# A change to a kernel

A Trainium2 kernel in raw Bass. Each change is traced through the code before it is run; then its result is given, and at the end why.

## The inputs

From the reference program:

~~~python
kernel_name = 'mk_gps_d1_gnn_r32_85af66'
~~~

The reference program's inputs, by name, type and shape:

~~~text
x: float32 [3125, 256]
src: int32 [50000]
dst: int32 [50000]
L0_gnn_W1: float32 [256, 128]
L0_gnn_b1: float32 [128]
L0_gnn_W2: float32 [128, 256]
L0_gnn_b2: float32 [256]
L0_mix_t: float32 [4]
L0_mix_w_qkv: float32 [256, 384]
L0_mix_mem_kv: float32 [2, 4, 32, 4]
L0_mix_w_out: float32 [128, 256]
L0_mix_b_out: float32 [256]
L0_mix_g_out: float32 [256]
L0_mix_g_pre: float32 [256]
L0_ffn_router_w: float32 [8, 256]
L0_ffn_w1: float32 [8, 256, 256]
L0_ffn_b1: float32 [8, 256]
L0_ffn_w2: float32 [8, 256, 256]
L0_ffn_b2: float32 [8, 256]
~~~

## The kernel

This version passes the check below. Parts that the changes do not touch are left out, as marked.

~~~python
from contextlib import ExitStack
import concourse.bass as bass
from concourse import mybir
ALU = mybir.AluOpType
ACT = mybir.ActivationFunctionType
AX = mybir.AxisListType
F32 = mybir.dt.float32
BF16 = mybir.dt.bfloat16
F16 = mybir.dt.float16
F32R = mybir.dt.float32r
I32 = mybir.dt.int32
P = 128
NODES, DIM, HID, EDGES = 3125, 256, 128, 50000
HEADS, HEAD_DIM, MEM = 4, 32, 4
EXPERTS = 8
W = 5
PT = 125
C = 5
SLOTS = C * W
# ... lines 20 to 24 left out
CH = STEPS // P
KEYS = SLOTS * W
NO_NODE = 4000
NO_KEY = 1000.0
UNIT = 8
# ... lines 30 to 48 stand in the diff
    def __init__(self, eng, sem):
        self.eng, self.sem, self.n, self.base = eng, sem, 0, 0
    def did(self, ins):
        ins.then_inc(self.sem, 1)
        self.n += 1
    def wait(self):
        self.eng.wait_ge(self.sem, self.base + self.n)
# ... lines 56 to 60 left out
def gps_layer(nc, x, src, dst, gnn_w1, gnn_b1, gnn_w2, gnn_b2, w_qkv, mem_kv, w_out, b_out, g_out,
              g_pre, router_w, moe_w1, moe_b1, moe_w2, moe_b2, out):
    ctx = ExitStack()
    with ctx:
        def sb(name, shape, dt, scope=ctx):
            return scope.enter_context(nc.sbuf_tensor(name, shape, dt))
        def sem(name):
            return ctx.enter_context(nc.semaphore(name))
        psA, psB, psC, psD = (ctx.enter_context(nc.psum_tensor(f"ps{n}", [P, 1024], F32)) for n in "ABCD")
        ident = sb("ident", [P, P], F32)
        ident_row = sb("ident_row", [P, P], F32)
# ... lines 72 to 87 left out
        stats = sb("stats", [P, SLOTS, 6], F32)
        mv = sb("mv", [P, SLOTS, 2], F32)
        rstd = sb("rstd", [P, SLOTS], F32)
        small = sb("small", [P, 4, SLOTS], F32)
# ... lines 92 to 98 stand in the diff
        HOT_BYTES = 2 * UNIT * 2 * P * 2
        HS2_BYTES = SLOTS * 2 * HID * 2
        COUNTS_AT = SUMS_BYTES + HS2_BYTES + HOT_BYTES + 2 * 2 * HID * 4
        with ExitStack() as st:
            used = 0
            def early(name, shape, dt):
                nonlocal used
                size = {F32: 4, I32: 4, F16: 2, BF16: 2}[dt]
                for n in shape[1:]:
                    size *= n
                used += size
                return sb(name, shape, dt, st)
# ... lines 111 to 123 left out
            prev_w = early("prev_w", [P, TCH], I32)
            w_of_s = early("w_of_s", [P, CH], F32)
# ... lines 126 to 132 stand in the diff
            wcat = early("wcat", [P, 2, HID + QKV], F32)
# ... lines 134 to 142 left out
            qred = early("qred", [P, SLOTS * HEADS], F32)
            ctx_sb = early("ctx_sb", [P, P + 1], F32)
            ctx_m = early("ctx_m", [P, P], F32)
# ... lines 146 to 152 stand in the diff
            up_to(SUMS_BYTES, "hs2")
# ... lines 154 to 176 left out
        with ExitStack() as st:
# ... lines 178 to 181 left out
            hs2 = sb("hs2", [P, SLOTS, 2, HID], F16, st)
            hot = sb("hot", [P, 2, UNIT // PAIR, 2, P, PAIR], BF16, st)
            sum_both = sb("sum_both", [P, 2, 2 * HID], F32, st)
# ... lines 185 to 198 stand in the diff
            member = sb("member", [P, W, EXPERTS], BF16, st)
# ... lines 200 to 208 left out
            pick = sb("pick", [P, 2, W, EXPERTS], F32, st)
            picked = sb("picked", [P, 2, W, EXPERTS], F32, st)
            place_of = sb("place_of", [P, W, EXPERTS], F32, st)
            place_f = sb("place_f", [P, 2, W], F32, st)
            place = sb("place", [P, 2, SLOTS], I32, st)
# ... lines 214 to 220 left out
            past_n = sb("past_n", [1, MOE_TILES, EXPERTS], F32, st)
            tile_e = sb("tile_e", [1, MOE_TILES], F32, st)
            tile_n = sb("tile_n", [1, MOE_TILES], F32, st)
# ... lines 224 to 238 stand in the diff
            g_sb = sb("g_sb", [P, 2, 2, SLOT], F32, st)
            h_hi = sb("h_hi", [P, 2, 2, SLOT], F32R, st)
            h_lo = sb("h_lo", [P, 2, 2, SLOT], F32R, st)
            y = sb("y", [P, 3, 2, DIM], F32, st)
        pads = sem("pads")
# ... lines 244 to 247 left out
        in_w1, in_w2 = sem("in_w1"), sem("in_w2")
        vector_done = sem("vector_done")
# ... lines 250 to 288 left out
        acc_mixed = sem("acc_mixed")
# ... lines 290 to 293 left out
        summed = sem("summed")
# ... lines 295 to 298 left out
        tok_ok = sem("tok_ok")
# ... lines 300 to 302 left out
        w_hi_ok = sem("w_hi_ok")
        w_lo_ok = sem("w_lo_ok")
# ... lines 305 to 313 left out
        members_ok = sem("members_ok")
        weights_in_row = sem("weights_in_row")
        rank_in = sem("rank_in")
        place_ok = sem("place_ok")
        total_in = sem("total_in")
        table_ok = sem("table_ok")
        spread = sem("spread")
        tok_transposed = sem("tok_transposed")
        slots_in = [sem(f"slots_in{b}") for b in range(X_BUFS)]
# ... lines 323 to 338 stand in the diff
        hs_high_ok = sem("hs_high_ok")
# ... lines 340 to 345 left out
        second_sums_ok = sem("second_sums_ok")
# ... lines 347 to 353 stand in the diff
        TOKEN_PARTS = ((0, 0, W, psA[:, 0:W * P]), (1, 0, 3, psA[:, W * P:8 * P]), (1, 3, W, psC[:, DIM:2 * DIM]))
        LOGITS, RANKS, TOTAL = psC[0:PT, 512:512 + W * EXPERTS], psC[0:PT, 576:576 + W * EXPERTS], psC[0:1, 640:640 + EXPERTS]
# ... lines 356 to 359 left out
        acc_v = acc[:, :, :].rearrange("p (c m) f -> p c (m f)", m=W)
# ... lines 361 to 366 left out
        def sum_place(k, g):
            return sum_both[:, (SG * k + g) % 2, 0:HID * len(SUM_GROUPS[g])]
        @block.sync
        def _(sp):
# ... lines 371 to 377 stand in the diff
                sp.dma_start(e_sb[n_last:n_last + 1, TCH - 1, 0:tail], e[(full + n_last) * P:EDGES].rearrange("(p e) -> p e", p=1)).then_inc(in_edges, 16)
            ends = dst[0:(EDGES // P) * P].rearrange("(t e) -> t e", e=P)[:, P - 1:P]
            sp.dma_start(prev_dst[1:P, 0:1], ends[0:P - 1, :], allow_slow_non_contiguous=True).then_inc(in_edges, 16)
# ... lines 381 to 384 left out
            for lo, hi in ((0, 112), (112, PT)):
                sp.dma_start(acc_v[lo:hi], x_v[lo:hi]).then_inc(in_x, 16)
            loads = [
# ... lines 388 to 394 left out
                (b2_all[:, :], gnn_b2.rearrange("(a f) -> a f", a=1).to_broadcast([P, DIM])),
                (bout_all[:, :], b_out.rearrange("(a f) -> a f", a=1).to_broadcast([P, DIM])),
                (gout_all[:, :], g_out.rearrange("(a f) -> a f", a=1).to_broadcast([P, DIM])),
# ... lines 398 to 419 stand in the diff
                sp.wait_ge(kept_ok[k], 16)
# ... lines 421 to 465 stand in the diff
            pool.iota(iota_s[:, :], [[1, STEPS]], base=0, channel_multiplier=0, **kw).then_inc(consts, 1)
            pool.iota(t_of16[:, :], [[P, TCH]], base=0, channel_multiplier=1, **kw).then_inc(consts, 1)
            pool.iota(s_of[:, :], [[P, CH]], base=0, channel_multiplier=1, **kw).then_inc(consts, 1)
            pool.iota(ident_row[:, :], [[1, P]], base=0, channel_multiplier=0, **kw).then_inc(consts, 1)
            pool.iota(ident_col[:, :], [[0, 1]], base=0, channel_multiplier=1, **kw).then_inc(consts, 1)
            pool.iota(iota_j[:, :, :], [[1, P], [0, PAIR]], base=0, channel_multiplier=0, **kw).then_inc(consts, 1)
            pool.memset(ones16[:, :], 1.0).then_inc(consts, 1)
# ... lines 473 to 497 stand in the diff
        @block.vector
        def _(v):
# ... lines 500 to 505 left out
            v.tensor_scalar(ident[:], ident_row[:], ident_col[:], None, ALU.is_equal).then_inc(ident_ok, 1)
# ... lines 507 to 532 left out
            v.scalar_tensor_tensor(r_in[:], outside[:], NO_KEY, psB[:], ALU.mult, ALU.add).then_inc(q_used, 1)
            v.wait_ge(q_spread, 3)
            v.scalar_tensor_tensor(key, outside[:].rearrange("p (g s) -> p g s", s=PAIR), NO_KEY,
                                   psC[:].rearrange("p (g s) -> p g s", s=PAIR), ALU.mult, ALU.add).then_inc(q_used, 1)
# ... lines 537 to 671 left out
            def hs_low(c, n):
                v.wait_ge(hs_high_ok, n + 1)
                v.scalar_tensor_tensor(hs2[0:PT, bass.ds(W * c, W), 1, :], hs[0:PT, bass.ds(W * c, W), :], scale[0:PT, 0:1],
                                       hs2[0:PT, bass.ds(W * c, W), 0, :], ALU.mult, ALU.subtract).then_inc(hs_low_ok, 1)
            v.wait_ge(attention_pe, 2)
            kv_ = qkv[0:PT, :, HID:2 * HID]
            for c in range(C):
                kc = kv_[:, W * c:W * c + W, :]
                v.tensor_tensor(kc, kc, psA[0:PT, 256:256 + HID].unsqueeze(1).to_broadcast([PT, W, HID]), ALU.subtract).then_inc(k_sub, 1)
            v.nop().then_inc(attention_dve, 1)
            v.tensor_copy(memvT[:, 0:P], psB[0:MEM, 256:256 + P]).then_inc(attention_dve, 1)
            st.did(v.tensor_copy(memkT[:], psB[0:MEM, 0:P]))
            st.wait()
            v.tensor_tensor(memkT[:], memkT[:], psA[0:MEM, 256:256 + HID], ALU.subtract).then_inc(attention_dve, 1)
# ... lines 686 to 702 left out
            v.tensor_copy(ctxT[:], psB[:, 0:P]).then_inc(attention_dve, 1)
# ... lines 704 to 712 stand in the diff
                v.wait_ge(attended, g + 1)
                v.tensor_tensor(mix[0:PT, n0:n0 + tiles, :], (psC, psB)[g % 2][0:PT, 0:DIM * tiles].rearrange("p (t f) -> p t f", f=DIM),
                                bout_all[0:PT, :].unsqueeze(1).to_broadcast([PT, tiles, DIM]), ALU.add).then_inc(attended_ok, 1)
# ... lines 716 to 724 left out
            v.wait_ge(projected_h_ok, SLOTS)
            st.wait()
            def sums_add(nth, g):
                v.wait_ge(sums_out, SG * nth + g + 1)
                to = sum_place(nth, g).rearrange("p (d f) -> p d f", f=HID)
                v.tensor_tensor(to, sum_parts(g)[:, :, 0, :], to, ALU.add).then_inc(sums_added, 1)
            def sums_low(chunk, nth, g):
                v.wait_ge(sums_high_ok, SG * nth + g + 1)
                v.scalar_tensor_tensor(sum_part(1, chunk, g), sum_place(nth, g), 1.0 / P, sum_part(0, chunk, g),
                                       ALU.mult, ALU.subtract).then_inc(sums_low_ok, 1)
            for layer in range(2):
                if layer == 0:
                    due = {UNITS // 2 - 1: 0, UNITS - 3: 1}
                    for k in range(CH):
# ... lines 739 to 750 left out
                        if k == CH - 1:
# ... lines 752 to 756 left out
                            sums_low(k, k, SG - 1)
                        else:
                            sums_low(k, k, SG - 2)
# ... lines 760 to 765 stand in the diff
                post_v = post[0:PT, :].rearrange("p (d f) -> p d f", d=W)
                if layer == 0:
                    for c in range(C):
# ... lines 769 to 778 left out
                        v.scalar_tensor_tensor(hs[0:PT, bass.ds(W * c, W), :], post_v, 0.0, dv, ALU.max, ALU.mult).then_inc(hs_ok, 1)
# ... lines 780 to 787 left out
            v.wait_ge(consts, CONSTS + 1)
# ... lines 789 to 798 stand in the diff
                st.did(v.tensor_copy(logit[0:PT], LOGITS.rearrange("p (n e) -> p n e", e=EXPERTS)))
                st.wait()
                for d in range(W):
                    st.did(v.max(top[0:PT, d, :], logit[0:PT, d, :]))
                st.wait()
                for d in range(W):
                    st.did(v.max_index(topi[0:PT, d, :], top[0:PT, d, :], logit[0:PT, d, :]))
                v.tensor_tensor(gap[0:PT], top[0:PT, :, 1], top[0:PT, :, 0], ALU.subtract).then_inc(logit_ok, 1)
                st.wait()
                for j in range(2):
                    st.did(v.tensor_tensor(pick[0:PT, j], ident_row[0:PT, 0:EXPERTS].unsqueeze(1).to_broadcast([PT, W, EXPERTS]),
                                           topi[0:PT, :, j:j + 1].to_broadcast([PT, W, EXPERTS]), ALU.is_equal))
                st.wait()
                v.tensor_tensor(member[0:PT], pick[0:PT, 0], pick[0:PT, 1], ALU.add).then_inc(member_ok, 1)
                v.wait_ge(prob_exp, c + 1)
                st.did(v.tensor_scalar(gap[0:PT], odds[0:PT], 1.0, None, ALU.add))
                st.wait()
                st.did(v.reciprocal(share[0:PT, 0], gap[0:PT]))
                st.wait()
# ... lines 818 to 825 stand in the diff
                                       region_at[0:PT].unsqueeze(1).to_broadcast([PT, W, EXPERTS]), ALU.add))
                st.did(v.tensor_reduce(members[0:PT], member[0:PT].rearrange("p n e -> p e n"), AX.X, ALU.add))
                st.wait()
                v.tensor_tensor(passed[0:PT], passed[0:PT], members[0:PT], ALU.add).then_inc(members_ok, 1)
                st.did(v.tensor_tensor(picked[0:PT], pick[0:PT], place_of[0:PT].unsqueeze(1).to_broadcast([PT, 2, W, EXPERTS]), ALU.mult))
                st.wait()
                st.did(v.tensor_reduce(place_f[0:PT], picked[0:PT], AX.X, ALU.add))
                st.wait()
                v.tensor_copy(place[0:PT, :, W * c:W * c + W], place_f[0:PT]).then_inc(place_ok, 1)
# ... lines 835 to 841 stand in the diff
                for d in NODE_ORDER:
# ... lines 843 to 848 left out
                for d in range(W):
# ... lines 850 to 880 stand in the diff
            st.did(v.tensor_copy(tiles_i[:], tiles_f[:]))
# ... lines 882 to 894 left out
            v.tensor_scalar(tab_e[:], tile_e[:], EXPERTS - 1.0, None, ALU.min).then_inc(table_ok, 1)
# ... lines 896 to 902 left out
            v.tensor_scalar(tab_r[:], tile_at_r[:], float(EXPERTS * REGION), None, ALU.min).then_inc(table_ok, 1)
            v.wait_ge(table_ok, 2)
            for t in range(-2, MOE_TILES):
                if t + 2 < MOE_TILES:
                    n = t + 2
                    v.wait_ge(slots_high_ok, n + 1)
                    if n >= 2:
                        v.wait_ge(upped, 2 * n - 2)
                    v.tensor_tensor(xT_lo[:, n % 2], psA[:, 512 * (n % 2):512 * (n % 2) + 512].rearrange("p (k s) -> p k s", k=2),
                                    xT_hi[:, n % 2].bitcast(F32), ALU.subtract).then_inc(slots_low_ok, 1)
# ... lines 913 to 920 stand in the diff
                    v.wait_ge(hidden_high_ok, n + 1)
# ... lines 922 to 931 stand in the diff
            for q, ps in ((q_wt, psA), (q_r, psB), (q_key, psC), (q_b, psD)):
# ... lines 933 to 1048 left out
            def add_sum(buf, i, nth):
                g, a, d = SUM_LIST[i]
                first, last = d == SUM_GROUPS[g][0], d == SUM_GROUPS[g][-1]
# ... lines 1052 to 1070 left out
            for layer in range(2):
                if layer == 0:
# ... lines 1073 to 1083 left out
                    pe.wait_ge(sums_low_ok, SG * CH)
# ... lines 1085 to 1087 left out
                else:
# ... lines 1089 to 1094 left out
                    pe.wait_ge(sums_low_ok, SG * (2 * CH - 1))
            def merge_transposed(c):
                if c:
                    pe.wait_ge(second_sums_ok, 2 * c)
                for d in range(W):
# ... lines 1100 to 1102 left out
                    for k in SECOND_ORDER:
                        if k == SECOND_ORDER[-1] and c == 0 and d == 0:
                            pe.wait_ge(sums_low_ok, SG * 2 * CH)
# ... lines 1106 to 1109 left out
            def times_w2(c):
# ... lines 1111 to 1114 left out
                    pe.wait_ge(token_full_ok, 3 * (c - 1))
                for d in NODE_ORDER:
# ... lines 1117 to 1136 stand in the diff
                m.then_inc(logit_in, 1)
            def ranks(c):
                pe.wait_ge(member_ok, c + 1)
                pe.matmul(RANKS, before[0:PT, 0:PT], member[0:PT, :, :].rearrange("p n e -> p (n e)"), start=True, stop=False, skip_group_check=True)
                if c:
                    pe.wait_ge(members_ok, c)
                    pe.matmul(RANKS.rearrange("p (n e) -> p n e", e=EXPERTS), all_ones[0:PT, 0:PT], passed[0:PT, :].unsqueeze(1).to_broadcast([PT, W, EXPERTS]),
                              start=False, stop=False, skip_group_check=True)
                for d in range(W - 1):
                    m = pe.matmul(RANKS[:, EXPERTS * (d + 1):].rearrange("p (n e) -> p n e", e=EXPERTS), all_ones[0:PT, 0:PT],
                                  member[0:PT, d:d + 1, :].to_broadcast([PT, W - 1 - d, EXPERTS]), start=False, stop=d == W - 2, skip_group_check=True)
                m.then_inc(rank_in, 1)
# ... lines 1149 to 1170 stand in the diff
            def expert_of(n):
                return pe.value_load(tab_e[0:1, n:n + 1], min_val=0, max_val=EXPERTS - 1)
            for t in range(-2, MOE_TILES):
                if t + 2 < MOE_TILES:
                    n = t + 2
                    pe.wait_ge(slots_in[n % X_BUFS], 16 * (n // X_BUFS + 1))
                    if n >= 2:
                        pe.wait_ge(slots_low_ok, n - 1)
                    for q in range(2):
                        for k in range(2):
                            at = 512 * (n % 2) + SLOT * k + P * q
                            m = pe.transpose(psA[:, at:at + P], xs[:, n % X_BUFS, q, P * k:P * k + P], ident[:, :])
# ... lines 1183 to 1189 stand in the diff
                        if n:
# ... lines 1191 to 1197 stand in the diff
                    e = expert_of(t)
                    pe.wait_ge(hidden_low_ok, t + 1)
                    if t >= 2:
# ... lines 1201 to 1211 stand in the diff
            sa = Steps(act, scalar_done)
# ... lines 1213 to 1217 left out
            def xn_copy(n):
# ... lines 1219 to 1221 left out
                act.copy(xnT[:, n % 2, :, :], psB[:, 512 * (n % 2):512 * (n % 2) + 256].rearrange("p (k q) -> p k q", k=2)[:, :, 0:PT]).then_inc(xn_transposed_ok, 1)
            def q_exponential(c):
                act.wait_ge(q_sub, c + 1)
# ... lines 1225 to 1232 stand in the diff
                act.wait_ge(built, 2 * unit + 2)
                act.copy(counts[:, k % BUFFERS, UNIT * u:UNIT * u + UNIT, :].rearrange("p (h s) j -> p h (s j)", h=2),
                         (psA, psD)[unit % 2][:, :].rearrange("p (h x) -> p h x", h=2)[:, :, 0:GROUP * KEYS]).then_inc(counts_ok, 1)
            xn_copy(0)
            for n in range(SLOTS):
# ... lines 1238 to 1240 left out
                act.copy(hs[0:PT, n, :], psC[0:PT, 512 * (n % 2):512 * (n % 2) + HID]).then_inc(projected_h_ok, 1)
# ... lines 1242 to 1257 left out
            def hs_high(layer):
                act.wait_ge(scale_ok, layer + 1)
                with act.Fori(0, C) as c:
                    act.activation(hs2[0:PT, bass.ds(W * c, W), 0, :], hs[0:PT, bass.ds(W * c, W), :], ACT.Copy, scale=scale[0:PT, 0:1]).then_inc(hs_high_ok, 1)
# ... lines 1262 to 1267 left out
            for g, (n0, tiles) in enumerate(TILE_GROUPS):
# ... lines 1269 to 1271 left out
                act.copy(qT[:, g % 2, 0:PT * tiles], psD[:, 512 * (g % 2):512 * (g % 2) + PT * tiles]).then_inc(q_transposed_ok, 1)
# ... lines 1273 to 1276 left out
            sa.wait()
# ... lines 1278 to 1280 left out
            for layer in range(2):
                def sums_high(chunk, nth, g):
                    if SG * nth + g >= 2:
                        act.wait_ge(sums_low_ok, SG * nth + g - 1)
                    act.wait_ge(summed, SG * nth + g + 1)
                    act.copy(sum_place(nth, g).rearrange("p (d f) -> p d f", f=HID), sum_parts(g)[:, :, 1, :]).then_inc(sums_out, 1)
                    act.wait_ge(sums_added, SG * nth + g + 1)
                    act.activation(sum_part(0, chunk, g), sum_place(nth, g), ACT.Copy, scale=1.0 / P).then_inc(sums_high_ok, 1)
                if layer == 0:
                    due = {UNITS // 2 - 1: 0, UNITS - 3: 1}
                    for k in range(CH):
# ... lines 1292 to 1295 left out
                        for g in range(SG - 1 if k < CH - 1 else 0, SG):
# ... lines 1297 to 1302 stand in the diff
                            sums_high(k, CH + i, g)
            def agg_copy(c):
                act.wait_ge(merged, C + c + 1)
                act.wait_ge(second_in, c + 1)
                act.copy(aggT[:, 0:4, 0:PT], psD[:, 0:4 * PT].rearrange("p (d q) -> p d q", d=4)).then_inc(second_sums_ok, 1)
                act.copy(aggT[:, 4, 0:PT], psD[:, 512:512 + PT]).then_inc(second_sums_ok, 1)
# ... lines 1309 to 1311 left out
            def token_copies(c):
                act.wait_ge(tok_transposed, c + 1)
                if c:
                    act.wait_ge(logit_in, c)
# ... lines 1316 to 1345 stand in the diff
                    act.wait_ge(slots_transposed, n + 1)
# ... lines 1347 to 1357 stand in the diff
                    for h in range(2):
                        act.wait_ge(upped, 2 * n + h + 1)
                        act.activation(g_sb[:, n % 2, h, :], psB[:, 512 * h:512 * h + SLOT], ACT.Gelu,
                                       bias=bias_now[:, n % 2, h:h + 1]).then_inc(hidden_ok, 1)
                    act.wait_ge(hidden_ok, 2 * n + 2)
                    act.copy(h_hi[:, n % 2], g_sb[:, n % 2]).then_inc(hidden_high_ok, 1)
# ... lines 1364 to 1384 left out
~~~

## The check

Each version is built for the chip and then run in the instruction-level simulator with its race detector on. The run must end, and the outputs must be finite and agree with the reference within bounds. A version can fail by a data race, a semaphore race, a deadlock, NaN or inf, wrong values, a read of memory that it has not written, or a refusal by the build. The simulator fills memory that was never written with NaN and refuses most reads of bytes that still belong to an earlier tile. The race detector takes semaphore waits and drains, with what follows from them, as order. Queue order serves between TensorE's matmuls and transposes, except in the row-tile case below; on another engine it does not order a compute instruction's write after an earlier compute instruction's read, whatever the distance. It also counts as data races, when nothing orders them, two engines on one PSUM bank and 32-partition quadrant, reads included; two matmuls from different row tiles of one tiling mode into one bank and quadrant; and two Pool instructions in which different Q7 cores both read or both write the same 16 partitions, the cores being counted from each operand's start partition. A wait on an engine's compute instruction covers its earlier compute instructions. Most reads of SBUF or PSUM bytes last written under another tensor's name are refused, padding included.

## Change 1, to the kernel above

~~~diff
--- before.py
+++ after.py
@@ -30,19 +30,19 @@
 GROUP = 4
 UNITS = P // UNIT
 PAIR = 2
-BUFFERS = 3
+BUFFERS = 2
 SPILLED = CH - BUFFERS
 SECOND_ORDER = [*range(SPILLED, CH), *range(SPILLED)]
 SUM_GROUPS = ((0, 1), (2, 3), (4,))
 SG = len(SUM_GROUPS)
 QKV = 3 * HID
-ROW = DIM + EXPERTS + 1
+ROW = DIM + 2 * EXPERTS
 SLOT = 256
 REGION = -(-NODES // SLOT) * SLOT
 MOE_TILES = (2 * NODES + EXPERTS * (SLOT - 1)) // SLOT
 X_BUFS = 4
-SKIP = 4095
-assert SKIP >= NODES
+SKIP = 8191
+assert SKIP >= 2 * NODES
 assert EDGE_TILES + WINDOWS - 1 <= STEPS and SLOTS * PT == NODES
 TILE_GROUPS = [(n, min(4, SLOTS - n)) for n in range(0, SLOTS, 4)]
 class Steps:
@@ -92,7 +92,6 @@
         mnorm = sb("mnorm", [P, SLOTS], F32)
         xnorm = sb("xnorm", [P, SLOTS], F32)
         wr = sb("wr", [P, 2, EXPERTS], F32)
-        eb2 = sb("eb2", [3 * 32, DIM], F32R)
         eb1 = sb("eb1", [P, 2 * EXPERTS], F32)
         SUMS_BYTES = (2 * CH * W * HID * 2 + W * HID * 4 + W * P * 4)
         COUNTS_BYTES = KEYS * P * 2
@@ -126,7 +125,6 @@
             cnt = early("cnt", [P, CH * W], F16)
             b2_all = early("b2_all", [P, DIM], F32)
             bout_all = early("bout_all", [P, DIM], F32)
-            eb2_raw = early("eb2_raw", [3 * 32, DIM], F32)
             rw_nat = early("rw_nat", [EXPERTS, DIM], F32)
             eb1_nat = early("eb1_nat", [2 * EXPERTS, P], F32)
             xnT = early("xnT", [P, 2, 2, PT], F32)
@@ -146,7 +144,7 @@
             ctxT = early("ctxT", [P, P], F32)
             wmix = early("wmix", [P, DIM], F32)
             zinv = early("zinv", [P, 1], F32)
-            zeros = early("zeros", [P, 130], F32)
+            zeros = early("zeros", [P, 136], F32)
             wout = early("wout", [P, DIM], F32)
             qT = early("qT", [P, 2, 4 * PT], F32)
             gout_all = early("gout_all", [P, DIM], F32)
@@ -185,14 +183,31 @@
             counts = sb("counts", [P, BUFFERS, P, KEYS], F16, st)
             counts5 = counts[:, :, :, :].rearrange("p r s (a d) -> p r a d s", d=W)
         slots = nc.dram_tensor("expert_slots", [EXPERTS * REGION + SLOT, ROW], F32).ap()
+        expert_out = nc.dram_tensor("expert_out", [2 * NODES, DIM], F32).ap()
         kept = nc.dram_tensor("kept_counts", [SPILLED, P, P * KEYS], F16).ap()
+        W_BYTES = EXPERTS * 2 * DIM * 4
         with ExitStack() as st:
-            w_hi = sb("w_hi", [P, 2, EXPERTS, 2, DIM], F32R, st)
+            sb("before_b2", [P, HS2_BYTES], mybir.dt.uint8, st)
+            b2_rows = sb("b2_rows", [P, EXPERTS, DIM], F32, st)
+            sb("before_w1", [P, COUNTS_AT - SUMS_BYTES - HS2_BYTES - EXPERTS * DIM * 4], mybir.dt.uint8, st)
+            with ExitStack() as late:
+                with ExitStack() as raw:
+                    w1_raw = sb("w1_raw", [P, EXPERTS, 2, DIM], F32, raw)
+                w1_split = sb("w1_split", [P, 2, EXPERTS, 2, DIM], F32R, late)
+                with ExitStack() as tokens:
+                    rows = sb("rows", [P, C, W, ROW], F32, tokens)
+                    tokT = sb("tokT", [P, 2, W * PT], F32, tokens)
+                xs = sb("xs", [P, X_BUFS, 2, ROW], F32, late)
+                w1_now = sb("w1_now", [P, 2, 2, 2, DIM], F32R, late)
+                xT_lo = sb("xT_lo", [P, 2, 2, SLOT], F32R, late)
+            with ExitStack() as last:
+                back = sb("back", [P, C, 2, W * DIM], F32, last)
+            LATE = 2 * W_BYTES + C * W * ROW * 4 + 2 * W * PT * 4
+            sb("before_w2", [P, LATE], mybir.dt.uint8, st)
             with ExitStack() as raw:
-                w_raw = sb("w_raw", [P, 2, EXPERTS, 2, DIM], F32, raw)
-            w_lo = sb("w_lo", [P, 2, EXPERTS, 2, DIM], F32R, st)
-            rows = sb("rows", [P, 2, W, ROW], F32, st)
-            tokT = sb("tokT", [P, 2, W * PT], F32, st)
+                w2_raw = sb("w2_raw", [P, EXPERTS, 2, DIM], F32, raw)
+            w2_lo = sb("w2_lo", [P, EXPERTS, 2, DIM], F32R, st)
+            w2_hi = sb("w2_hi", [P, EXPERTS, 2, DIM], F32R, st)
             row_of = sb("row_of", [P, SLOTS], F32, st)
             before = sb("before", [P, P], BF16, st)
             all_ones = sb("all_ones", [P, P], BF16, st)
@@ -224,15 +239,9 @@
             tile_at_r = sb("tile_at_r", [1, MOE_TILES], F32, st)
             tab_e = sb("tab_e", [1, MOE_TILES], I32, st)
             tab_r = sb("tab_r", [1, MOE_TILES], I32, st)
-            b2_raw = sb("b2_raw", [64, EXPERTS * DIM], F32, st)
-            b2_both = sb("b2_both", [64, EXPERTS, DIM], F32R, st)
-            b2_ones = sb("b2_ones", [64, P], F32R, st)
-            w1_now = sb("w1_now", [P, 2, 2, 2, DIM], F32R, st)
             bias_now = sb("bias_now", [P, 2, 2], F32, st)
             gate = sb("gate", [P, 2, 2], F32, st)
             to_row = sb("to_row", [P, 3, 2], I32, st)
-            xs = sb("xs", [P, X_BUFS, 2, ROW], F32, st)
-            xT_lo = sb("xT_lo", [P, 2, 2, SLOT], F32R, st)
         experts_from.close()
         with ExitStack() as st:
             xT_hi = sb("xT_hi", [P, 2, 2, SLOT], F32R, st)
@@ -323,16 +332,19 @@
         slots_transposed = sem("slots_transposed")
         slots_high_ok = sem("slots_high_ok")
         slots_low_ok = sem("slots_low_ok")
-        b2_clear = sem("b2_clear")
         in_b2 = sem("in_b2")
-        b2_ok = sem("b2_ok")
-        w1_now_in = [sem(f"w1_now_in{b}") for b in range(2)]
+        b2_added = sem("b2_added")
+        w1_now_ok = sem("w1_now_ok")
         gate_row_ok = sem("gate_row_ok")
         gate_ok = sem("gate_ok")
         upped = sem("upped")
         down = sem("down")
         y_ok = sem("y_ok")
-        added = sem("added")
+        returned = [sem(f"returned{b}") for b in range(3)]
+        back_in = [sem(f"back_in{c}") for c in range(C)]
+        out_ready = sem("out_ready")
+        acc_tok_ok = sem("acc_tok_ok")
+        first_back_ok = sem("first_back_ok")
         merged = sem("merged")
         merge_used = sem("merge_used")
         hs_ok = sem("hs_ok")
@@ -347,7 +359,6 @@
         second_in = sem("second_in")
         second_ok = sem("second_ok")
         stored = sem("stored")
-        tok_added = sem("tok_added")
         kept_ok = [sem(f"kept_ok{k}") for k in range(SPILLED)]
         back_ok = [sem(f"back_ok{k}") for k in range(SPILLED)]
         block = ctx.enter_context(nc.Block())
@@ -371,7 +382,7 @@
             full = (TCH - 1) * P
             n_last = EDGES // P - full
             tail = EDGES - (EDGES // P) * P
-            sp.wait_ge(pads, 4)
+            sp.wait_ge(pads, 3)
             for e_sb, e in ((e_dst, dst), (e_src, src)):
                 sp.dma_start(e_sb[:, 0:TCH - 1, :], e[0:full * P].rearrange("(c p e) -> p c e", p=P, e=P)).then_inc(in_edges, 16)
                 sp.dma_start(e_sb[0:n_last, TCH - 1, :], e[full * P:(full + n_last) * P].rearrange("(p e) -> p e", e=P)).then_inc(in_edges, 16)
@@ -398,22 +409,22 @@
                 (gpre[:, 0:1], g_pre[0:P].rearrange("(p a) -> p a", a=1)),
                 (gpre[:, 1:2], g_pre[P:DIM].rearrange("(p a) -> p a", a=1)),
                 (rw_nat[:, :], router_w),
-                (eb2_raw[0:EXPERTS, :], moe_b2),
-                (eb2_raw[32:32 + EXPERTS, :], moe_b2),
-                (eb2_raw[64:64 + EXPERTS, :], moe_b2),
                 (eb1_nat[:, :], moe_b1.rearrange("e (h p) -> (e h) p", p=P)),
             ]
             for to, frm in loads:
                 sp.dma_start(to, frm).then_inc(in_w, 16)
-            assert len(loads) == 17
+            assert len(loads) == 14
             sp.wait_ge(zeros_ok, 1)
             sp.wait_ge(in_x, 32)
             for e in range(EXPERTS + 1):
                 size = REGION if e < EXPERTS else SLOT
-                run = 130 if e < EXPERTS else 106
+                run = 136
                 sp.dma_start(slots[REGION * e:REGION * e + size, :].rearrange("(p s) f -> p (s f)", p=P).rearrange("p (a b) -> p a b", b=run),
                              zeros[:, 0:run].unsqueeze(1).to_broadcast([P, size * ROW // P // run, run])).then_inc(zeroed, 16)
             for k in range(SPILLED):
+                if k == 1:
+                    sp.wait_ge(acc_mixed, C)
+                    sp.dma_start(w2_raw[:, :, :, :].rearrange("p e k f -> p (e k) f"), moe_w2.rearrange("e (k p) f -> p (e k) f", p=P)).then_inc(in_w2, 16)
                 sp.wait_ge(counts_ok, UNITS * (k + 1))
                 sp.dma_start(kept[k], counts[:, k % BUFFERS].rearrange("p s j -> p (s j)")).then_inc(kept_ok[k], 16)
             for k in range(SPILLED):
@@ -421,45 +432,38 @@
                 sp.wait_ge(summed, SG * (CH + k + 1))
                 sp.dma_start(counts[:, (SPILLED + k) % BUFFERS].rearrange("p s j -> p (s j)"),
                              kept[k]).then_inc(back_ok[k], 16)
-            sp.wait_ge(summed, SG * 2 * CH)
-            for i, w, loaded in ((0, moe_w1, in_w1), (1, moe_w2, in_w2)):
-                sp.dma_start(w_raw[:, i, :, :, :].rearrange("p e k f -> p (e k) f"), w.rearrange("e (k p) f -> p (e k) f", p=P)).then_inc(loaded, 16)
+            sp.wait_ge(summed, SG * (2 * CH - 1))
+            sp.dma_start(w1_raw[:, :, :, :].rearrange("p e k f -> p (e k) f"), moe_w1.rearrange("e (k p) f -> p (e k) f", p=P)).then_inc(in_w1, 16)
+            sp.dma_start(b2_rows[:, :, :].rearrange("p e f -> p (e f)"),
+                         moe_b2.rearrange("(a e) f -> a (e f)", a=1).to_broadcast([P, EXPERTS * DIM])).then_inc(in_b2, 16)
+            sp.wait_ge(table_ok, 2)
+            sp.wait_ge(spread, 16 * 2 * SLOTS)
+            for n in range(MOE_TILES):
+                at = sp.value_load(tab_r[0:1, n:n + 1], min_val=0, max_val=EXPERTS * REGION)
+                if n >= X_BUFS:
+                    sp.wait_ge(slots_transposed, n - X_BUFS + 1)
+                    sp.wait_ge(gate_ok, n - X_BUFS + 1)
+                    sp.wait_ge(gate_row_ok, n - X_BUFS + 1)
+                sp.dma_start(xs[:, n % X_BUFS], slots[bass.ds(at, SLOT), :].rearrange("(p q) f -> p q f", q=2)).then_inc(slots_in[n % X_BUFS], 16)
+            for b in range(3):
+                sp.wait_ge(returned[b], 32 * ((MOE_TILES - b + 2) // 3))
+            back_v = expert_out.rearrange("(j c p m) f -> p c j (m f)", j=2, p=PT, m=W)
             out_v = out.rearrange("(c p m) f -> p c (m f)", p=PT, m=W)
-            sp.wait_ge(b2_clear, 1)
-            for part in range(2):
-                sp.dma_start(b2_raw[32 * part:32 * part + 1, :], moe_b2.rearrange("(a e) f -> a (e f)", a=1)).then_inc(in_b2, 16)
             for c in range(C):
-                sp.wait_ge(tok_added, c + 1)
+                for lo, hi in ((0, 112), (112, PT)):
+                    sp.dma_start(back[lo:hi, c], back_v[lo:hi, c]).then_inc(back_in[c], 16)
+            for c in range(C):
+                sp.wait_ge(out_ready, c + 1)
                 for lo, hi in ((0, 112), (112, PT)):
                     sp.dma_start(out_v[lo:hi, c], acc_v[lo:hi, c]).then_inc(stored, 16)
-            sp.wait_ge(table_ok, 2)
-            sp.wait_ge(spread, 16 * 2 * SLOTS)
-            sp.wait_ge(w_lo_ok, 2)
-            for t in range(-2, MOE_TILES):
-                if t + 2 < MOE_TILES:
-                    n = t + 2
-                    at = sp.value_load(tab_r[0:1, n:n + 1], min_val=0, max_val=EXPERTS * REGION)
-                    if n >= X_BUFS:
-                        sp.wait_ge(slots_transposed, n - X_BUFS + 1)
-                        sp.wait_ge(gate_ok, n - X_BUFS + 1)
-                        sp.wait_ge(gate_row_ok, n - X_BUFS + 1)
-                    sp.dma_start(xs[:, n % X_BUFS], slots[bass.ds(at, SLOT), :].rearrange("(p q) f -> p q f", q=2)).then_inc(slots_in[n % X_BUFS], 16)
-                if t >= 0:
-                    e = sp.value_load(tab_e[0:1, t:t + 1], min_val=0, max_val=EXPERTS - 1)
-                    if t >= 2:
-                        sp.wait_ge(upped, 2 * t - 2)
-                    for part, w in enumerate((w_hi, w_lo)):
-                        sp.dma_start(w1_now[:, t % 2, part].bitcast(F32), w[:, 0, bass.ds(e, 1), :, :].rearrange("p a k f -> p (a k) f").bitcast(F32)).then_inc(w1_now_in[t % 2], 16)
             sp.wait_ge(stored, 32 * C)
-            sp.wait_ge(added, 16 * 2 * MOE_TILES)
-        IN_W = 16 * 17
+        IN_W = 16 * 14
         IN_EDGES = 16 * 10
         @block.gpsimd
         def _(pool):
             pool.memset(e_dst[:, TCH - 1, :], NO_NODE).then_inc(pads, 1)
             pool.memset(e_src[:, TCH - 1, :], 0).then_inc(pads, 1)
             pool.memset(prev_dst[:, :], 0).then_inc(pads, 1)
-            pool.memset(eb2_raw[:, :], 0).then_inc(pads, 1)
             pool.memset(zeros[:, :], 0).then_inc(zeros_ok, 1)
             kw = dict(allow_small_or_imprecise_dtypes=True)
             pool.iota(t_of[:, :], [[P, TCH]], base=0, channel_multiplier=1, **kw).then_inc(consts, 1)
@@ -473,25 +477,21 @@
             pool.memset(ones_row[:, :], 1.0).then_inc(consts, 1)
             pool.wait_ge(summed, SG * 2 * CH)
             pool.iota(row_of[:, :].rearrange("p (c m) -> p c m", m=W), [[PT * W, C], [1, W]], base=-SKIP, channel_multiplier=W, **kw).then_inc(consts, 1)
-            pool.memset(b2_raw[:, :], 0).then_inc(b2_clear, 1)
             pool.wait_ge(zeroed, 16 * (EXPERTS + 1))
             for c in range(C):
-                pool.wait_ge(weights_in_row, c + 1)
+                pool.wait_ge(weights_in_row, 2 * c + 2)
                 pool.wait_ge(place_ok, c + 1)
                 for d in range(W):
                     for j in range(2):
                         n = W * c + d
-                        pool.indirect_dma_start(slots[:, :], bass.IndirectOffsetOnAxis(place[0:PT, j, n:n + 1], 0), rows[0:PT, c % 2, d, :],
+                        pool.indirect_dma_start(slots[:, :], bass.IndirectOffsetOnAxis(place[0:PT, j, n:n + 1], 0), rows[0:PT, c, d, :],
                                                 None).then_inc(spread, 16)
-            pool.wait_ge(stored, 32 * C)
             for t in range(MOE_TILES):
-                if t:
-                    pool.wait_ge(added, 16 * 2 * t)
+                pool.wait_ge(gate_row_ok, t + 1)
                 for q in range(2):
                     pool.wait_ge(y_ok, 2 * t + q + 1)
-                    pool.wait_ge(gate_row_ok, t + 1)
-                    pool.indirect_dma_start(out[:, :], bass.IndirectOffsetOnAxis(to_row[:, t % 3, q:q + 1], 0), y[:, t % 3, q, :], None,
-                                            bounds_check=NODES - 1, oob_is_err=False, compute_op=ALU.add).then_inc(added, 16)
+                    pool.indirect_dma_start(expert_out[:, :], bass.IndirectOffsetOnAxis(to_row[:, t % 3, q:q + 1], 0), y[:, t % 3, q, :], None,
+                                            bounds_check=2 * NODES - 1, oob_is_err=False).then_inc(returned[t % 3], 16)
         CONSTS = 9
         FIRST = 9
         assert FIRST + P // UNIT == SLOTS
@@ -704,9 +704,6 @@
             v.wait_ge(router_in, 1)
             v.tensor_copy(wr[:], psD[:, 0:2 * EXPERTS].rearrange("p (k e) -> p k e", k=2)).then_inc(router_ok, 1)
             v.tensor_copy(eb1[:], psD[:, 128:128 + 2 * EXPERTS]).then_inc(router_ok, 1)
-            st.did(v.tensor_copy(eb2[:], eb2_raw[:]))
-            st.wait()
-            st.did(v.tensor_tensor(eb2[32:64, :], eb2_raw[32:64, :], eb2[32:64, :].bitcast(F32), ALU.subtract))
             v.wait_ge(attention_pe, 5)
             v.tensor_copy(wmix[:], psB[:, 256:256 + DIM]).then_inc(attention_dve, 1)
             for g, (n0, tiles) in enumerate(TILE_GROUPS):
@@ -760,6 +757,9 @@
                             sums_add(k, SG - 1)
                 else:
                     for i, k in enumerate(SECOND_ORDER):
+                        if i == 1:
+                            v.wait_ge(w_hi_ok, 1)
+                            v.tensor_tensor(w2_lo[:], w2_raw[:], w2_hi[:].bitcast(F32), ALU.subtract).then_inc(w_lo_ok, 1)
                         for g in range(SG):
                             sums_add(CH + i, g)
                             sums_low(k, CH + i, g)
@@ -789,10 +789,11 @@
             st.did(v.tensor_scalar(before[:], ident_row[:], ident_col[:], None, ALU.is_gt))
             st.did(v.tensor_scalar(all_ones[:], ident_row[:], 0.0, 1.0, ALU.mult, ALU.add))
             st.did(v.tensor_scalar(region_at[:], ident_row[:, 0:EXPERTS], float(REGION), None, ALU.mult))
-            st.did(v.tensor_scalar(b2_ones[:], ident_row[0:64], 0.0, 1.0, ALU.mult, ALU.add))
             st.did(v.memset(passed[:], 0.0))
             st.did(v.tensor_tensor(upto[:], ident_row[0:1, 0:EXPERTS].unsqueeze(1).to_broadcast([1, EXPERTS, EXPERTS]),
                                    ident_row[0:1, 0:EXPERTS].unsqueeze(2).to_broadcast([1, EXPERTS, EXPERTS]), ALU.is_le))
+            v.wait_ge(w_hi_ok, 2)
+            v.tensor_tensor(w1_split[:, 0], w1_raw[:], w1_split[:, 1].bitcast(F32), ALU.subtract).then_inc(w_lo_ok, 1)
             st.wait()
             def router(c):
                 v.wait_ge(logit_in, c + 1)
@@ -818,8 +819,10 @@
                 st.did(v.tensor_tensor(share[0:PT, 1], odds[0:PT], share[0:PT, 0], ALU.mult))
                 st.wait()
                 st.did(v.tensor_tensor(picked[0:PT], pick[0:PT], share[0:PT].unsqueeze(3).to_broadcast([PT, 2, W, EXPERTS]), ALU.mult))
-                st.wait()
-                v.tensor_tensor(rows[0:PT, c % 2, :, DIM:DIM + EXPERTS], picked[0:PT, 0], picked[0:PT, 1], ALU.add).then_inc(weights_in_row, 1)
+                v.scalar_tensor_tensor(rows[0:PT, c, :, DIM + EXPERTS:ROW], pick[0:PT, 1], float(NODES),
+                                       row_of[0:PT, W * c:W * c + W].unsqueeze(2).to_broadcast([PT, W, EXPERTS]), ALU.mult, ALU.add).then_inc(weights_in_row, 1)
+                st.wait()
+                v.tensor_tensor(rows[0:PT, c, :, DIM:DIM + EXPERTS], picked[0:PT, 0], picked[0:PT, 1], ALU.add).then_inc(weights_in_row, 1)
             def slot_places(c):
                 v.wait_ge(rank_in, c + 1)
                 st.did(v.tensor_tensor(place_of[0:PT], RANKS.rearrange("p (n e) -> p n e", e=EXPERTS),
@@ -835,7 +838,7 @@
             st.wait()
             for c in range(C):
                 a = acc[0:PT, W * c:W * c + W, :]
-                tok = rows[0:PT, c % 2]
+                tok = rows[0:PT, c]
                 if c == 0:
                     v.wait_ge(acc_mixed, C)
                 v.wait_ge(second_in, c + 2)
@@ -850,31 +853,19 @@
                     st.did(v.bn_aggr(mv[0:PT, d, :], stats[0:PT, d, :]))
                 st.wait()
                 v.tensor_scalar(small[0:PT, 2, 0:W], mv[0:PT, 0:W, 1], 1e-5, None, ALU.add).then_inc(var_ok, 1)
-                if c >= 2:
-                    slot_places(c - 2)
+                if c >= 1:
+                    router(c - 1)
                 v.wait_ge(std_ok, c + 3)
                 st.did(v.reciprocal(rstd[0:PT, 0:W], small[0:PT, 3, 0:W]))
                 st.wait()
-                if c >= 2:
-                    v.wait_ge(spread, 16 * 2 * W * (c - 1))
                 for d in range(W):
                     v.tensor_scalar(tok[:, d, 0:DIM], a[:, d, :], mv[0:PT, d, 0:1], rstd[0:PT, d:d + 1], ALU.subtract, ALU.mult).then_inc(tok_ok, 1)
-                v.tensor_copy(tok[:, :, DIM + EXPERTS], row_of[0:PT, W * c:W * c + W]).then_inc(tok_ok, 1)
-                v.wait_ge(tok_ok, (W + 1) * (c + 1))
-                v.tensor_tensor(a, a, tok[:, :, 0:DIM], ALU.add).then_inc(tok_added, 1)
+                v.wait_ge(tok_ok, W * (c + 1))
+                v.tensor_tensor(a, a, tok[:, :, 0:DIM], ALU.add).then_inc(acc_tok_ok, 1)
                 if c >= 1:
-                    router(c - 1)
-            slot_places(C - 2)
+                    slot_places(c - 1)
             router(C - 1)
             slot_places(C - 1)
-            v.wait_ge(in_b2, 32)
-            st.did(v.tensor_copy(b2_both[:].rearrange("p e f -> p (e f)"), b2_raw[:]))
-            st.wait()
-            v.tensor_tensor(b2_both[32:64].rearrange("p e f -> p (e f)"), b2_raw[32:64], b2_both[32:64].rearrange("p e f -> p (e f)").bitcast(F32),
-                            ALU.subtract).then_inc(b2_ok, 1)
-            for n, i in enumerate((1, 0)):
-                v.wait_ge(w_hi_ok, n + 1)
-                v.tensor_tensor(w_lo[:, i], w_raw[:, i], w_hi[:, i].bitcast(F32), ALU.subtract).then_inc(w_lo_ok, 1)
             v.wait_ge(total_in, 1)
             st.did(v.tensor_scalar(tiles_f[:], TOTAL, 1.0 / SLOT, 0.498, ALU.mult, ALU.add))
             st.wait()
@@ -913,8 +904,9 @@
                 if t >= 0:
                     e = v.value_load(tab_e[0:1, t:t + 1], min_val=0, max_val=EXPERTS - 1)
                     if t >= 3:
-                        v.wait_ge(added, 16 * 2 * (t - 2))
-                    v.tensor_scalar(to_row[:, t % 3, :], xs[:, t % X_BUFS, :, DIM + EXPERTS], float(SKIP), None, ALU.add).then_inc(gate_row_ok, 1)
+                        v.wait_ge(returned[t % 3], 32 * (t // 3))
+                    v.tensor_scalar(to_row[:, t % 3, :], xs[:, t % X_BUFS, :, bass.ds(e + (DIM + EXPERTS), 1)].rearrange("p q a -> p (q a)"), float(SKIP), None,
+                                    ALU.add).then_inc(gate_row_ok, 1)
                     v.tensor_copy(gate[:, t % 2, :], xs[:, t % X_BUFS, :, bass.ds(DIM + e, 1)].rearrange("p q a -> p (q a)")).then_inc(gate_ok, 1)
                 if 0 <= t + 1 < MOE_TILES:
                     n = t + 1
@@ -922,10 +914,24 @@
                     v.tensor_tensor(h_lo[:, n % 2], g_sb[:, n % 2], h_hi[:, n % 2].bitcast(F32), ALU.subtract).then_inc(hidden_low_ok, 1)
                 if t >= 0:
                     v.wait_ge(gate_ok, t + 1)
+                    if t == 0:
+                        v.wait_ge(in_b2, 16)
                     for q in range(2):
                         v.wait_ge(down, 2 * t + q + 1)
-                        v.tensor_scalar(y[:, t % 3, q, :], (psC, psD)[q][:, 512 * (t % 2):512 * (t % 2) + DIM], gate[:, t % 2, q:q + 1], None,
-                                        ALU.mult).then_inc(y_ok, 1)
+                        v.tensor_tensor(y[:, t % 3, q, :], (psC, psD)[q][:, 512 * (t % 2):512 * (t % 2) + DIM],
+                                        b2_rows[:, bass.ds(e, 1), :].rearrange("p a f -> p (a f)"), ALU.add).then_inc(b2_added, 1)
+                    for q in range(2):
+                        v.wait_ge(b2_added, 2 * t + q + 1)
+                        v.tensor_scalar(y[:, t % 3, q, :], y[:, t % 3, q, :], gate[:, t % 2, q:q + 1], None, ALU.mult).then_inc(y_ok, 1)
+            for c in range(C):
+                a = acc_v[0:PT, c]
+                v.wait_ge(acc_tok_ok, c + 1)
+                v.wait_ge(back_in[c], 32)
+                v.tensor_tensor(a, a, back[0:PT, c, 0], ALU.add).then_inc(first_back_ok, 1)
+            for c in range(C):
+                a = acc_v[0:PT, c]
+                v.wait_ge(first_back_ok, c + 1)
+                v.tensor_tensor(a, a, back[0:PT, c, 1], ALU.add).then_inc(out_ready, 1)
         @block.tensor
         def _(pe):
             pe.wait_ge(q_ready, 1)
@@ -1117,20 +1123,20 @@
                     m = pe.matmul(w2_out(d), aggT[:, d, 0:PT], w2g[:], start=True, stop=True)
                 m.then_inc(second_in, 1)
             def token_transposes(c):
-                pe.wait_ge(tok_ok, (W + 1) * (c + 1))
+                pe.wait_ge(tok_ok, W * (c + 1))
                 if c:
                     pe.wait_ge(token_full_ok, 3 * c)
                 for j in range(2 * W):
                     if j == 8:
                         pe.wait_ge(second_ok, W * min(c + 1, C - 1) + 1)
                     o = psA[:, P * j:P * j + PT] if j < 8 else psC[:, DIM + P * (j - 8):DIM + P * (j - 8) + PT]
-                    m = pe.transpose(o, rows[0:PT, c % 2, j % W, P * (j // W):P * (j // W) + P], ident[0:PT, 0:PT])
+                    m = pe.transpose(o, rows[0:PT, c, j % W, P * (j // W):P * (j // W) + P], ident[0:PT, 0:PT])
                 m.then_inc(tok_transposed, 1)
             THREE = ((0, 0), (0, 1), (1, 0))
             def logits(c):
                 pe.wait_ge(token_full_ok, 3 * c + 3)
                 if c:
-                    pe.wait_ge(place_ok, c)
+                    pe.wait_ge(members_ok, c)
                 for d in range(W):
                     for k in range(2):
                         m = pe.matmul(LOGITS[:, EXPERTS * d:EXPERTS * d + EXPERTS], tokT[:, k, PT * d:PT * d + PT], wr[:, k, :], start=(k == 0), stop=(k == 1))
@@ -1149,22 +1155,19 @@
             merge_transposed(0)
             for c in range(C):
                 times_w2(c)
-                if c >= 2:
-                    ranks(c - 2)
                 if c >= 1:
                     token_transposes(c - 1)
+                    logits(c - 1)
                 if c < C - 1:
                     merge_transposed(c + 1)
                 if c >= 1:
-                    logits(c - 1)
+                    ranks(c - 1)
             token_transposes(C - 1)
-            ranks(C - 2)
             logits(C - 1)
             ranks(C - 1)
             pe.wait_ge(members_ok, C)
             pe.matmul(TOTAL, all_ones[0:PT, 0:1], passed[0:PT, :], start=True, stop=True).then_inc(total_in, 1)
             pe.wait_ge(w_lo_ok, 2)
-            pe.wait_ge(b2_ok, 1)
             pe.wait_ge(table_ok, 2)
             pe.wait_ge(token_full_ok, 3 * C)
             pe.wait_ge(second_ok, W * C)
@@ -1183,7 +1186,7 @@
                     m.then_inc(slots_transposed, 1)
                 if 0 <= t + 1 < MOE_TILES:
                     n = t + 1
-                    pe.wait_ge(w1_now_in[n % 2], 32 * (n // 2 + 1))
+                    pe.wait_ge(w1_now_ok, n + 1)
                     pe.wait_ge(slots_low_ok, n + 1)
                     for h in range(2):
                         at = 512 * h
@@ -1191,7 +1194,7 @@
                             pe.wait_ge(hidden_ok, 2 * n + h - 1)
                         for i, (a, b) in enumerate(THREE):
                             for k in range(2):
-                                m = pe.matmul(psB[:, at:at + SLOT], w1_now[:, n % 2, a, k, P * h:P * h + P],
+                                m = pe.matmul(psB[:, at:at + SLOT], w1_now[:, n % 2, 1 - a, k, P * h:P * h + P],
                                               (xT_hi, xT_lo)[b][:, n % 2, k, :], start=(i == 0 and k == 0), stop=(i == 2 and k == 1))
                         m.then_inc(upped, 1)
                 if t >= 0:
@@ -1201,11 +1204,10 @@
                         pe.wait_ge(y_ok, 2 * t - 2)
                     for q in range(2):
                         o = (psC, psD)[q][:, 512 * (t % 2):512 * (t % 2) + DIM]
-                        pe.matmul(o, b2_ones[:, :], b2_both[:, bass.ds(e, 1), :].rearrange("p a f -> p (a f)"), start=True, stop=False)
                         for i, (a, b) in enumerate(THREE):
                             for k in range(2):
                                 m = pe.matmul(o, (h_hi, h_lo)[a][:, t % 2, k, P * q:P * q + P],
-                                              (w_hi, w_lo)[b][:, 1, bass.ds(e, 1), k, :].rearrange("p a f -> p (a f)"), start=False, stop=(i == 2 and k == 1))
+                                              (w2_hi, w2_lo)[b][:, bass.ds(e, 1), k, :].rearrange("p a f -> p (a f)"), start=(i == 0 and k == 0), stop=(i == 2 and k == 1))
                         m.then_inc(down, 1)
         @block.scalar
         def _(act):
@@ -1225,8 +1227,6 @@
                 act.activation(qkv[0:PT, W * c:W * c + W, 0:HID], qkv[0:PT, W * c:W * c + W, 0:HID], ACT.Exp).then_inc(q_exp, 1)
             def take_counts(unit):
                 k, u = unit // UNITS, unit % UNITS
-                if u == 0 and k == 2:
-                    act.wait_ge(acc_mixed, C)
                 if u == 0 and k >= BUFFERS:
                     act.wait_ge(summed, SG * (k - BUFFERS + 1))
                     act.wait_ge(kept_ok[k - BUFFERS], 16)
@@ -1297,6 +1297,8 @@
                             sums_high(k, k, g)
                     hs_high(1)
                 else:
+                    act.wait_ge(in_w2, 16)
+                    act.copy(w2_hi[:], w2_raw[:]).then_inc(w_hi_ok, 1)
                     act.wait_ge(merged, C)
                     for i, k in enumerate(SECOND_ORDER):
                         for g in range(SG):
@@ -1316,30 +1318,28 @@
                 for k, d0, d1, ps in TOKEN_PARTS:
                     act.copy(tokT[:, k, PT * d0:PT * d1].rearrange("p (d q) -> p d q", q=PT),
                              ps.rearrange("p (d q) -> p d q", q=P)[:, :, 0:PT]).then_inc(token_full_ok, 1)
-            def weights_high(i):
-                act.wait_ge((in_w1, in_w2)[i], 16)
-                act.copy(w_hi[:, i], w_raw[:, i]).then_inc(w_hi_ok, 1)
             def odds_exp(c):
                 act.wait_ge(logit_ok, c + 1)
                 act.activation(odds[0:PT], gap[0:PT], ACT.Exp).then_inc(prob_exp, 1)
+            act.wait_ge(in_w1, 16)
+            act.copy(w1_split[:, 1], w1_raw[:]).then_inc(w_hi_ok, 1)
             agg_copy(0)
             for c in range(C):
+                if c >= 1:
+                    token_copies(c - 1)
                 std(c)
                 if c >= 1:
-                    token_copies(c - 1)
+                    odds_exp(c - 1)
                 if c < C - 1:
                     agg_copy(c + 1)
-                if c == 1:
-                    weights_high(1)
-                if c >= 1:
-                    odds_exp(c - 1)
             token_copies(C - 1)
             odds_exp(C - 1)
             act.wait_ge(merged, 2 * C)
-            weights_high(0)
             act.preload_act_table(ACT.Gelu)
             act.wait_ge(router_ok, 2)
             act.wait_ge(table_ok, 2)
+            act.wait_ge(spread, 16 * 2 * SLOTS)
+            act.wait_ge(w_lo_ok, 2)
             for t in range(-2, MOE_TILES):
                 if t + 2 < MOE_TILES:
                     n = t + 2
@@ -1347,11 +1347,12 @@
                     if n >= 2:
                         act.wait_ge(upped, 2 * n - 2)
                     act.copy(xT_hi[:, n % 2], psA[:, 512 * (n % 2):512 * (n % 2) + 512].rearrange("p (k s) -> p k s", k=2)).then_inc(slots_high_ok, 1)
+                    e = act.value_load(tab_e[0:1, n:n + 1], min_val=0, max_val=EXPERTS - 1)
+                    act.copy(w1_now[:, n % 2], w1_split[:, :, bass.ds(e, 1), :, :].rearrange("p s a k f -> p s (a k) f")).then_inc(w1_now_ok, 1)
+                    sa.did(act.copy(bias_now[:, n % 2, :], eb1[:, bass.ds(2 * e, 2)]))
+                    sa.wait()
                 if 0 <= t + 1 < MOE_TILES:
                     n = t + 1
-                    e = act.value_load(tab_e[0:1, n:n + 1], min_val=0, max_val=EXPERTS - 1)
-                    sa.did(act.copy(bias_now[:, n % 2, :], eb1[:, bass.ds(2 * e, 2)]))
-                    sa.wait()
                     if n >= 2:
                         act.wait_ge(hidden_low_ok, n - 1)
                         act.wait_ge(down, 2 * n - 2)
~~~

### Trace

1. Hunks in order.
- Constants: `BUFFERS` 2, `ROW` 272, `SKIP` 8191.
- `eb2`, `eb2_raw`, `b2_raw`, `b2_both`, `b2_ones` go; `zeros` is 136 wide.
- New layout: `b2_rows`, `w1_raw`/`w1_split`, `rows` (all C chunks), `tokT`, `xs`, `w1_now`, `xT_lo`, `back`, `w2_raw`, `w2_lo`, `w2_hi`; DRAM `expert_out`.
- New semaphores: `b2_added`, `w1_now_ok`, `returned[3]`, `back_in[C]`, `out_ready`, `acc_tok_ok`, `first_back_ok`.
- Sync: `pads` 3, 14 loads, zero run 136, earlier weight loads, `xs` loads, `back` loads, final stores.
- Pool: scatter into `expert_out`, no accumulate.
- Vector: weight splits moved, `router`/`slot_places` reordered, bias added on VectorE, final adds.
- Tensor: `ranks`/`logits` reordered, `logits` waits on `members_ok`, bias matmul removed.
- Scalar: weight copies moved, `token_copies` before `std`, `w1_now` and `bias_now` copied under tile t+2.

2. Counts.
- REGION = 13·256 = 3328. 3328·272/128 = 7072 = 52·136, and 256·272/128 = 544 = 4·136, so the zero DMA shapes divide.
- Three memsets increment `pads`, and 17−3 = 14 loads match `IN_W`.
- MOE_TILES = (6250+2040)//256 = 32. `returned[b]` needs 32·11, 32·11 and 32·10; tiles with t%3 = 0, 1, 2 number 11, 11, 10.
- `weights_in_row` now gets two increments per chunk, against the wait 2c+2. `tok_ok` gets W per chunk.
- All of these agree.

3. Layout.
- `w1_raw` closes its scope, so `w1_split[:, 0]` (16384 B) lies on it. ScalarE writes the high part into half 1, and VectorE writes the low part in place over `w1_raw`. The matmul index `1 - a` matches: a=0 picks the high half.
- `LATE` = 32768+27200+5000 = 64968 B pads past `w1_split`, `rows`, `tokT`.
- `xs` (8704), `w1_now` (8192), `xT_lo` (4096) overlay `rows`. Sync and ScalarE both wait `spread >= 16*2*SLOTS` before writing there.
- `back` is 5·2·1280·4 = 51200 B over the same area. It is loaded after all `returned`, which follow the last `y`.
- The value of CH and the total space are left out.

4. `w2_raw` load at k == 1 after `acc_mixed >= C`. The wait removed from `take_counts` guarded a third counts buffer that no longer exists. Which early tensors lie under `w2_raw` cannot be formed from the printed lines. `w_hi_ok` counts w2 first, then w1, and VectorE waits 1 and then 2, in the same order. TensorE waits `w_lo_ok >= 2` before its expert loop.

5. Router reorder: does any cycle form? Chunk c=1:
- TensorE: `times_w2(1)`, `token_transposes(0)` (needs `tok_ok` 5 and `second_ok >= 6`), `logits(0)`, `merge_transposed(2)`, `ranks(0)`.
- VectorE: first the PSUM reads of chunk 1 (`second_ok`, lines left out), then `var_ok`, `router(0)`, the `std_ok` wait, tokens, `slot_places(0)`.
- ScalarE: `token_copies(0)`, `std(1)`, `odds_exp(0)`, `agg_copy(2)`.
- `router(0)` needs `prob_exp` 1, after `std(1)`, which needs `var_ok`, already issued before `router`.
- `merge_transposed(2)` needs `second_sums_ok >= 4` from `agg_copy(1)`, done in trip 0.
- No instruction in this trip waits on a later one.

6. PSUM bank of LOGITS, RANKS, TOTAL (psC columns 512 onward, one bank).
- `logits(c)` waits `members_ok >= c`. In `slot_places(c-1)` the RANKS read comes before `st.wait()` and the `members_ok` increment, so that read is complete.
- `ranks(c)` waits `member_ok`, which comes after the LOGITS copy and its `st.wait()`.
- `member` is rewritten in `router(c)` after `logit_in` c+1, which follows `ranks(c-1)` on TensorE.
- `pick` is rewritten in `router(c)` after the `picked` product of `slot_places(c-1)`, which a `st.wait()` closed.
- `picked` written in `slot_places` against its read in `router`'s last add: `members_ok` path aside, the `st.wait()` on later vector instructions covers it.

7. Row indices. For an expert e picked second, column 264+e holds NODES + row − SKIP; otherwise row − SKIP. Adding SKIP gives rows 0..6249. Empty slots hold zero and give 8191, dropped by `bounds_check=2*NODES-1`. Each row of `expert_out` is written once before `back` reads it. `rows[..., DIM+EXPERTS:ROW]` is written in `router(c)` and read only by the scatter, behind `weights_in_row`.

8. `y` and `to_row`: VectorE waits `returned[t%3] >= 32*(t//3)` before rewriting slot t%3. At t=3 that is 32, both scatters of tile 0. A semaphore per slot keeps tile t's increments out until tile t is produced. `gate` is rewritten at t+2, after the `b2_added` waits of tile t+1, which cover tile t's multiplies. `b2_rows` is read after `in_b2`.

9. `w1_now[:, n % 2]` written by ScalarE for n = t+2: its readers are the matmuls of tile n−2, and `act.wait_ge(upped, 2 * n - 2)` stands before the copy. That wait closes it.

10. `bias_now[:, n % 2, :]`, now written under `n = t + 2`. Its readers are `act.activation(g_sb..., ACT.Gelu, bias=bias_now[:, n % 2, h:h + 1])` under `n = t + 1`.
- t=−2: write slot 0 (tile 0).
- t=−1: write slot 1 (tile 1), then gelu of tile 0 reads slot 0.
- t=0: write slot 0 (tile 2), then gelu of tile 1 reads slot 1.
- The value is not overwritten too early in program order. Is the write at t=0 ordered after the read at t=−1? After the gelu stands `act.wait_ge(hidden_ok, 2 * n + 2)` with n=0, so ScalarE itself waits for both activations to complete. The write follows that wait.
- Middle trip t=10: slot 0 gets tile 12, last read by tile 10's gelu at t=9, covered likewise. `sa.wait()` orders the read after the write.

11. Deadlock in the expert loop? ScalarE at trip t needs `upped >= 2t+2` (tile t). TensorE issues tile t's up matmuls at its trip t−1, needing `w1_now_ok >= t+1` (ScalarE trip t−2) and `hidden_ok >= 2t+h−1` (tile t−1's gelu, ScalarE trip t−2). Both come earlier, and that wait was there before.

12. `xT_lo` overlays the `rows`/`tokT` area and is written by VectorE after `slots_high_ok`, which follows ScalarE's `spread` wait. `w1_split` read by ScalarE follows `w_lo_ok >= 2`. `w1_raw` and `b2_rows` load after `summed >= SG*(2*CH-1)`, while the last second-layer chunk still runs. `w1_raw` covers only the first 16384 B from `COUNTS_AT`; one counts buffer is 128·125·2 = 32000 B. The last chunk is k = SPILLED−1, in buffer (2·SPILLED−1)%2 = 1, so buffer 0 is free. `b2_rows` (8192 B) sits on `hot` (8192 B) if the lines left out place `hs2` as the padding implies. ScalarE's copy into `w1_split[:, 1]` (bytes 16384–32768) reaches 768 B into buffer 1, but it follows ScalarE's last `sums_high`, which waited `summed` for all sums.

13. Operands: a four-dimensional `act.copy` with one register offset into float32r. The `y` add has one PSUM input, which is allowed. The in-place float32r subtract has both inputs starting at partition 0.

14. Weighing. No printed line shows a missing order, a wrong count or a cycle. The riskiest new accesses are the early `w1_raw` load over counts buffer 0, closed by `sp.wait_ge(summed, SG * (2 * CH - 1))`, and the `w2_raw` load, closed by `acc_mixed` only if the unprinted layout agrees. The forecast is a pass, with a residual chance of a race or build refusal in the layout.

Verdict before the run: it passes the check (chance of passing: 62 in 100).

### Result

The version passed the check. It also gave the right result on a Trainium2 chip.

## Why change 1 passed

A near version failed with a data race:

~~~text
PsumBankConflict: PSUM bank conflict (core 0): PE WRITE(psC) and the earlier DVE READ(psC) both use PSUM bank 5, partitions 0-31, and nothing orders them: the earlier instruction is DVE instruction #740 and engine PE is only synchronized with DVE instructions through #738.
Prior Instruction I-2419 : DVE TensorTensor wait:S[rank_in]>=4 out=[dt.float32@place_of_set:[[40, 125], [1, 40]]] in=[dt.float32@psC_set+576:[[1024, 125], [1, 40]], dt.float32@region_at_set:[[8, 125], [0, 5], [1, 8]]] op=AluOpType.add  update:S[vector_done]++1
[cut]
~~~

From that version to this one:

~~~diff
--- before.py
+++ after.py
@@ -1137,5 +1137,5 @@
                 pe.wait_ge(token_full_ok, 3 * c + 3)
                 if c:
-                    pe.wait_ge(weights_in_row, 2 * c)
+                    pe.wait_ge(members_ok, c)
                 for d in range(W):
                     for k in range(2):
~~~

LOGITS (psC from column 512), RANKS (from 576) and TOTAL (from 640) share one 2 KiB PSUM bank, which the message calls bank 5. The rule comes from the Trainium skill page "PSUM — Partial Sum Buffer": two engines on one bank and quadrant collide even on disjoint columns, with an error status and wrong data on trn2.

On this bank `logits(c)` on TensorE comes right behind VectorE's `slot_places(c - 1)`, which reads RANKS. `pe.wait_ge(members_ok, c)` orders them: the `place_of` read is followed by `st.wait()`, and only then by the add that increments `members_ok`. In the earlier kernel `pe.wait_ge(place_ok, c)` did this job.

The near version waited `weights_in_row >= 2 * c`. Those increments come from `router(c - 1)`, which VectorE issues before `slot_places(c - 1)`, so the RANKS read is not covered. The message names that read: I-2419, waiting `rank_in>=4` (chunk 3), input `psC_set+576`, DVE instruction #740, while TensorE was synchronized only through #738. The TensorE write is cut from the message; it is likely a matmul of `logits(4)`, which has only `token_transposes(4)` between it and `ranks(3)`. For `logits(1)` to `logits(3)`, `token_transposes(c)` waits `second_ok >= W * (c + 1) + 1`, the first increment of chunk c + 1 (in lines left out), which VectorE issues after `slot_places(c - 1)`. For c = 4 the `min(c + 1, C - 1)` holds that wait at chunk 4, and `tok_ok` of chunk 4 also comes before `slot_places(3)`, so only the last trip depends on this line.

The trace in hindsight. Step 6 decided it: it named the shared bank and closed it with `members_ok >= c` behind `st.wait()`, the line the near version lacked. 

Step 3 left CH and the total space open. Step 5 rested on the unprinted `second_ok` increments, and steps 4 and 12 on the unprinted placement of `hs2` and of the early tensors under `w2_raw`. The result settles these: the build found space, the race detector found no unordered access at the `w1_raw`, `b2_rows` and `w2_raw` loads, and the chip run gave the right result. Step 14 ranked the `w1_raw` and `w2_raw` loads as riskiest, while the near failure lay in the bank of step 6.

To carry over. When stages that share one PSUM bank are reordered and a TensorE wait is moved to another semaphore, check that its increment comes after the other engine's last read of that bank, on any columns. Run the trip after the loop by hand, since other waits may cover the trips inside it.
